# A change to a kernel

A Trainium2 kernel in Tile. Each change is traced through the code before it is run; then its result is given, and at the end why.

## The inputs

From the reference program:

~~~python
kernel_name = 'mk_conv_preact_d2_conv_nchw256_329d81'
~~~

The reference program's inputs, by name, type and shape:

~~~text
x: float32 [4, 256, 48, 48]
L0_conv_conv_w: float32 [256, 256, 3, 3]
L0_conv_conv_b: float32 [256]
L0_conv_bn_gamma: float32 [256]
L0_conv_bn_beta: float32 [256]
L0_conv_bn_mean: float32 [256]
L0_conv_bn_var: float32 [256]
L0_conv_qkv_w: float32 [768, 256]
L0_conv_qkv_b: float32 [768]
L0_conv_proj_w: float32 [256, 256]
L0_conv_proj_b: float32 [256]
L1_conv_W_cat: float32 [45, 256, 3, 3]
L1_conv_W_scale: float32 [256, 1536, 1, 1]
L1_conv_gamma: float32 [256]
L1_conv_beta: float32 [256]
~~~

## The kernel

This version passes the check below. Parts that the changes do not touch are left out, as marked.

~~~python
from contextlib import ExitStack
import concourse.bass as bass
import concourse.tile as tile
from concourse import mybir
from concourse.masks import make_identity
from concourse._compat import with_exitstack
F32 = mybir.dt.float32
AF = mybir.ActivationFunctionType
ALU = mybir.AluOpType
AX = mybir.AxisListType
PSUM = bass.MemoryType.PSUM
B, C, HH, WW = 4, 256, 48, 48
N = HH * WW
P = 128
NH = C // P
HEADS = 8
D = C // HEADS
QS = float(D) ** -0.5
R = 8
CH = R * WW
NCK = N // CH
NT = N // P
TPC = CH // P
GSIZE = C // 32
DILATIONS = (1, 6, 12, 24, 36)
NG = 9 * len(DILATIONS)
EPS = 1e-5
PADW = WW + 2
QC = 512
SAFE = 60.0
DIRECT = (5, 11)
CONV_B, BN_G, BN_B, BN_M, BN_V, Q_B, K_B, PROJ_B, G1, B1 = range(10)
NVEC = 10
@with_exitstack
def conv_preact_kernel(
# ... lines 36 to 42 left out
    proj_w: bass.AP,
    cat_w: bass.AP,
    scale_w: bass.AP,
    out: bass.AP,
):
    nc = tc.nc
    const = ctx.enter_context(tc.tile_pool(name="const", bufs=1))
    small = ctx.enter_context(tc.tile_pool(name="small", bufs=2))
    vec = const.tile([P, NVEC, NH], F32, tag="vec", name="vec")
    nc.gpsimd.dma_start(out=vec, in_=vecs)
    ident = const.tile([P, P], F32, tag="ident", name="ident")
    make_identity(nc, ident)
    gsum = const.tile([P, P // GSIZE], F32, tag="gsum", name="gsum")
    nc.vector.tensor_reduce(
        gsum, ident.rearrange("p (g k) -> p g k", k=GSIZE), AX.X, ALU.add
    )
    gmat = const.tile([P, P], F32, tag="gmat", name="gmat")
    nc.vector.tensor_scalar(
        gmat.rearrange("p (g k) -> p g k", k=GSIZE),
        gsum.unsqueeze(2).to_broadcast([P, P // GSIZE, GSIZE]),
        1.0 / GSIZE,
        None,
        ALU.mult,
    )
    def rstd_of(dst, var):
        nc.vector.tensor_scalar(dst, var, EPS, None, ALU.add)
        nc.scalar.activation(dst, dst, AF.Sqrt)
        nc.vector.reciprocal(dst, dst)
    def group_stats(t, psum_tile, pool, tag):
        st = pool.tile([P, NH, NCK, 6], F32, tag="gn_st", name=f"gn_st_{tag}")
        mv = pool.tile([P, NH, 2], F32, tag="gn_mv", name=f"gn_mv_{tag}")
        for h in range(NH):
            for c in range(NCK):
                nc.vector.bn_stats(st[:, h, c, :], t[:, h, c * CH : (c + 1) * CH])
            nc.vector.bn_aggr(mv[:, h, :], st[:, h].rearrange("p c s -> p (c s)"))
        return group_norm_of(mv, psum_tile, pool, tag)
    def group_norm_of(mv, psum_tile, pool, tag):
        mean = pool.tile([P, NH], F32, tag="gn_mean", name=f"gn_mean_{tag}")
        rstd = pool.tile([P, NH], F32, tag="gn_rstd", name=f"gn_rstd_{tag}")
        pm = psum_tile()
        nc.tensor.matmul(pm[:, :NH], gmat, mv[:, :, 0], start=True, stop=True)
        nc.vector.tensor_copy(mean, pm[:, :NH])
        d2 = pool.tile([P, NH], F32, tag="gn_d2", name=f"gn_d2_{tag}")
        nc.vector.tensor_tensor(d2, mv[:, :, 0], mean, ALU.subtract)
        nc.vector.tensor_tensor(d2, d2, d2, ALU.mult)
        nc.vector.tensor_tensor(d2, d2, mv[:, :, 1], ALU.add)
        pv = psum_tile()
        nc.tensor.matmul(pv[:, :NH], gmat, d2, start=True, stop=True)
        rstd_of(rstd, pv[:, :NH])
        return mean, rstd
    def normalized(pool, tag, name, t, mean, rstd):
        gn = pool.tile([P, NH, PADW * PADW], F32, tag=tag, name=name)
        gn = gn.rearrange("p h (r w) -> p h r w", w=PADW)
        nc.gpsimd.memset(gn[:, :, 0, :], 0.0)
        nc.gpsimd.memset(gn[:, :, PADW - 1, :], 0.0)
        nc.gpsimd.memset(gn[:, :, 1 : PADW - 1, 0], 0.0)
        nc.gpsimd.memset(gn[:, :, 1 : PADW - 1, PADW - 1], 0.0)
        for h in range(NH):
            nc.vector.tensor_scalar(
                gn[:, h, 1 : 1 + HH, 1 : 1 + WW],
                t[:, h, :].rearrange("p (r w) -> p r w", w=WW),
                mean[:, h : h + 1],
                rstd[:, h : h + 1],
                ALU.subtract,
                ALU.mult,
            )
        return gn
    def window(gn, h, r0, dy, dx):
        return gn[:, h, 1 + r0 + dy : 1 + r0 + dy + R, 1 + dx : 1 + dx + WW]
    def conv_norm(pool, tag):
        bn_s = pool.tile([P, NH], F32, tag="bn_s", name=f"bn_s_{tag}")
        bn_t = pool.tile([P, NH], F32, tag="bn_t", name=f"bn_t_{tag}")
        rstd_of(bn_s, vec[:, BN_V, :])
        nc.vector.tensor_tensor(bn_s, bn_s, vec[:, BN_G, :], ALU.mult)
        nc.vector.tensor_tensor(bn_t, vec[:, CONV_B, :], vec[:, BN_M, :], ALU.subtract)
        nc.vector.tensor_tensor(bn_t, bn_t, bn_s, ALU.mult)
        nc.vector.tensor_tensor(bn_t, bn_t, vec[:, BN_B, :], ALU.add)
        return bn_s, bn_t
    def batch_norm_of(yst, pool, tag):
        ymv = pool.tile([P, NH, 2], F32, tag="ymv", name=f"ymv_{tag}")
        ysc = pool.tile([P, NH], F32, tag="ysc", name=f"ysc_{tag}")
        ysh = pool.tile([P, NH], F32, tag="ysh", name=f"ysh_{tag}")
        for o in range(NH):
            nc.vector.bn_aggr(ymv[:, o, :], yst[:, o].rearrange("p c s -> p (c s)"))
        rstd_of(ysc, ymv[:, :, 1])
        nc.vector.tensor_tensor(ysc, ysc, vec[:, G1, :], ALU.mult)
        nc.vector.tensor_tensor(ysh, ymv[:, :, 0], ysc, ALU.mult)
        nc.vector.tensor_tensor(ysh, vec[:, B1, :], ysh, ALU.subtract)
        return ysc, ysh
    def general():
        x1_d = tc.dram_tile([B, P, NH, N], F32, name="g_x1")
        y_d = tc.dram_tile([B, P, NH, N], F32, name="g_y")
        st_d = tc.dram_tile([B, P, NH, NCK, 6], F32, name="g_st")
        with tc.tile_pool(name="g_x", bufs=1) as g_x, tc.tile_pool(
            name="g_s", bufs=2
        ) as g_s, tc.For_i(0, B, 1) as b:
            xt = g_x.tile([P, NH, N], F32, tag="gx", name="gx")
# ... lines 140 to 150 left out
            with tc.tile_pool(name="g_y", bufs=1) as g_y:
                yt = g_y.tile([P, NH, N], F32, tag="gy", name="gy")
                st = g_y.tile([P, NH, NCK, 6], F32, tag="gst", name="gst")
# ... lines 154 to 160 left out
        with tc.tile_pool(name="g_f", bufs=1) as g_f:
            st = g_f.tile([P, B, NH, NCK, 6], F32, tag="gst", name="gst_all")
            for b in range(B):
                nc.sync.dma_start(out=st[:, b], in_=st_d[b])
            sta = g_f.tile([P, NH, B * NCK, 6], F32, tag="gsta", name="gsta")
# ... lines 166 to 168 left out
            for b in range(B):
                yt = g_f.tile([P, NH, N], F32, tag="gy", name=f"gyf_{b}")
                xt = g_f.tile([P, NH, N], F32, tag="gx", name=f"gxf_{b}")
# ... lines 172 to 183 left out
    def general_layer0(xt, g_s):
        with tc.tile_pool(name="g_w0", bufs=1) as w0, tc.tile_pool(
            name="g_act0", bufs=1
        ) as act0, tc.tile_pool(name="g_work0", bufs=2) as work0, tc.tile_pool(
            name="g_ps_s", bufs=3, space=PSUM
        ) as ps_s, tc.tile_pool(name="g_ps_a", bufs=1, space=PSUM) as ps_a:
            wc = w0.tile([P, NH, 9, C], F32, tag="wc", name="g_wc")
            wqkv = w0.tile([P, NH, 3, C], F32, tag="wqkv", name="g_wqkv")
            wp = w0.tile([P, NH, C], F32, tag="wp", name="g_wp")
            vb = w0.tile([P, C], F32, tag="vb", name="g_vb")
# ... lines 194 to 197 left out
            ones = w0.tile([P, D], F32, tag="ones", name="g_ones")
            nc.vector.memset(ones, 1.0)
            neg = w0.tile([P, P], F32, tag="neg", name="g_neg")
            nc.vector.memset(neg, -1.0)
            bn_s, bn_t = conv_norm(w0, "g")
            def ps2(name):
                return ps_s.tile([P, 2, 512], F32, tag="s", name=name)
            mean, rstd = group_stats(xt, lambda: ps2("g_ps_st")[:, 0, :], g_s, "g0")
            gn = normalized(act0, "a", "g_gn", xt, mean, rstd)
            hid = act0.tile([P, NH, N], F32, tag="h", name="g_hid")
# ... lines 208 to 223 left out
            q = act0.tile([P, NH, PADW * PADW], F32, tag="a", name="g_q")
            k_ = act0.tile([P, NH, N], F32, tag="k", name="g_k")
            vT = act0.tile([P, NT, C], F32, tag="v", name="g_vT")
# ... lines 227 to 256 left out
            ao = act0.tile([P, NH, N], F32, tag="h", name="g_ao")
            for g in range(NH):
                for c in range(NCK):
                    cols = slice(c * CH, (c + 1) * CH)
                    mxp = work0.tile([P, TPC, 4, NCK], F32, tag="mxp", name=f"g_mxp_{g}_{c}")
                    mx = work0.tile([P, TPC, 4], F32, tag="mx", name=f"g_mx_{g}_{c}")
# ... lines 263 to 281 left out
                    mxb = work0.tile([P, TPC, P], F32, tag="mxb", name=f"g_mxb_{g}_{c}")
# ... lines 283 to 291 left out
                    mrow = work0.tile([P, CH], F32, tag="mrow", name=f"g_mrow_{g}_{c}")
                    nc.vector.tensor_copy(mrow, pt[:, 0, :CH])
                    num = ps_a.tile([P, 512], F32, tag="num", name=f"g_num_{g}_{c}")
                    den = ps_a.tile([P, 512], F32, tag="den", name=f"g_den_{g}_{c}")
                    for m in range(NT):
                        ps = []
                        for pair in range(2):
# ... lines 299 to 316 left out
                            p = work0.tile(
# ... lines 318 to 332 left out
                    rden = work0.tile([P, CH], F32, tag="rden", name=f"g_rden_{g}_{c}")
# ... lines 334 to 352 left out
    def general_layer1(xt, yt, st, g_s):
        with tc.tile_pool(name="g_w1", bufs=1) as w1, tc.tile_pool(
            name="g_work1", bufs=2
        ) as work1, tc.tile_pool(name="g_ps_1", bufs=1, space=PSUM) as ps_1:
            wcat = w1.tile([P, NH, 9, NG], F32, tag="wcat", name="g_wcat")
            wsc = w1.tile([P, (1 + len(DILATIONS)) * NH, C], F32, tag="wsc", name="g_wsc")
            nc.sync.dma_start(out=wcat, in_=cat_w)
            nc.sync.dma_start(out=wsc, in_=scale_w)
            def misc(name):
                return ps_1.tile([P, 512], F32, tag="misc", name=name, bufs=2)
# ... lines 363 to 365 left out
            for c in range(NCK):
# ... lines 367 to 377 left out
                lg = work1.tile([NG, CH], F32, tag="lw", name=f"g_lg_{c}")
# ... lines 379 to 385 left out
                mx = work1.tile([P, nb], F32, tag="mx1", name=f"g_mx1_{c}")
                nc.vector.tensor_reduce(mx, lt, AX.X, ALU.max)
                e = work1.tile([P, nb, 9], F32, tag="e1", name=f"g_e1_{c}")
# ... lines 389 to 392 left out
                sm = work1.tile([P, nb], F32, tag="sm1", name=f"g_sm1_{c}")
# ... lines 394 to 404 left out
                w = work1.tile([NG, CH], F32, tag="lw", name=f"g_w_{c}")
                nc.scalar.copy(w, pw[:NG, :CH])
                wv = w.rearrange("p (r w) -> p r w", w=WW)
                py = ps_1.tile([P, 2, 512], F32, tag="y", name=f"g_py_{c}")
                def mix(n, rhs):
                    for o in range(NH):
                        for i in range(NH):
                            nc.tensor.matmul(
                                py[:, o, :CH],
                                wsc[:, n * NH + i, o * P : (o + 1) * P],
                                rhs(i),
                                start=(n == 0 and i == 0),
                                stop=(n == len(DILATIONS) and i == NH - 1),
                            )
                mix(0, lambda i: window(gn, i, c * R, 0, 0))
                for n, d in enumerate(DILATIONS):
                    cat = work1.tile([P, NH, CH], F32, tag="cat", name=f"g_cat_{c}_{n}")
# ... lines 422 to 425 left out
                    for sy, sx in taps:
# ... lines 427 to 434 left out
                        pb = ps_1.tile([P, 512], F32, tag="w", name=f"g_wb_{c}_{k}", bufs=2)
# ... lines 436 to 452 left out
                        prod = work1.tile([P, NH, CH], F32, tag="prod", name=f"g_prod_{c}_{k}")
# ... lines 454 to 461 left out
    hsum = const.tile([P, P // D], F32, tag="hsum", name="hsum")
    nc.vector.tensor_reduce(hsum, ident.rearrange("p (g k) -> p g k", k=D), AX.X, ALU.add)
    hmat = const.tile([P, P], F32, tag="hmat", name="hmat")
# ... lines 465 to 468 left out
    bound = const.tile([P, B, NH], F32, tag="bound", name="bound")
    x1_d = tc.dram_tile([B, P, NH, N], F32, name="x1_d")
    with tc.tile_pool(name="w0", bufs=1) as w0, tc.tile_pool(
        name="act0", bufs=1
    ) as act0, tc.tile_pool(name="work0", bufs=2) as work0, tc.tile_pool(
        name="ps_s", bufs=3, space=PSUM
    ) as ps_s, tc.tile_pool(
        name="ps_a", bufs=1, space=PSUM
    ) as ps_a, tc.manual_schedule():
        def load_x(b):
            t = act0.tile([P, NH, N], F32, tag="x", name=f"x_{b}")
            for h in range(NH):
                nc.sync.dma_start(
                    out=t[:, h, :],
                    in_=x[b, h * P : (h + 1) * P].rearrange("c r w -> c (r w)"),
                )
            return t
        xt = load_x(0)
        wc = w0.tile([P, NH, 9, C], F32, tag="wc", name="wc")
        wqkv = w0.tile([P, NH, 3, C], F32, tag="wqkv", name="wqkv")
        wp = w0.tile([P, NH, C], F32, tag="wp", name="wp")
        vb = w0.tile([P, C], F32, tag="vb", name="vb")
# ... lines 491 to 495 left out
        ones = w0.tile([P, D], F32, tag="ones", name="ones")
        nc.gpsimd.memset(ones, 1.0)
        bn_s, bn_t = conv_norm(w0, "f")
        def ps2(name):
            return ps_s.tile([P, 2, 512], F32, tag="s", name=name)
        def ps_den(name):
            return ps_a.tile([P, 512], F32, tag="den", name=name)
        def qkv_of(b, gn):
            hid = act0.tile([P, NH, N], F32, tag="h", name=f"hid_{b}")
# ... lines 505 to 520 left out
            q = act0.tile([P, NH, PADW * PADW], F32, tag="a", name=f"q_{b}")
            k_ = act0.tile([P, NH, N], F32, tag="k", name=f"k_{b}")
            vT = act0.tile([P, NT, C], F32, tag="v", name=f"vT_{b}")
# ... lines 524 to 558 left out
        def bound_of(b, q, k_):
            qm = small.tile([P, NH], F32, tag="qm", name=f"qm_{b}")
            km = small.tile([P, NH], F32, tag="km", name=f"km_{b}")
# ... lines 562 to 571 left out
        def attention(b, q, k_, vT, spare):
            ao = act0.tile([P, NH, N], F32, tag="h", name=f"ao_{b}")
            units = [(g, q0) for q0 in range(0, N, QC) for g in range(NH)]
            heads = [slice(j * D, (j + 1) * D) for j in range(4)]
            def scores(u, m):
# ... lines 577 to 588 left out
                for pair in range(2):
                    p = work0.tile(
# ... lines 591 to 596 left out
            def weigh(u, m, ps):
                g, q0 = units[u]
                n = min(QC, N - q0)
                if m == 0:
                    state[u] = dict(
                        num=ps_a.tile([P, 512], F32, tag="num", name=f"num_{b}_{u}"),
                        acc=work0.tile([P, 4, QC], F32, tag="acc", name=f"acc_{b}_{u}"),
# ... lines 604 to 617 left out
                elif m == 0:
                    st["first"] = ps
                else:
                    for pair in range(2):
                        a = st["acc"][:, 2 * pair : 2 * pair + 2, :n]
                        other = st["first"][pair][:, :, :n] if m == 1 else a
                        nc.vector.tensor_tensor(a, other, ps[pair][:, :, :n], ALU.add)
                if m == NT - 1:
                    st["out"] = work0.tile([P, QC], F32, tag="out", name=f"no_{b}_{u}")
                    nc.vector.tensor_copy(st["out"][:, :n], st["num"][:, :n])
            def sums(u, rhs, start, stop):
                for j, r in enumerate(heads):
                    nc.tensor.matmul(state[u]["den"][r, : rhs[j].shape[1]], ones, rhs[j],
                                     start=start, stop=stop)
            def close(u):
                g, q0 = units[u]
                n = min(QC, N - q0)
                st = state.pop(u)
                state[u] = st
                sums(u, [st["acc"][:, j, :n] for j in range(4)], False, True)
                state.pop(u)
                t = work0.tile([P, QC], F32, tag="rden", name=f"rt_{b}_{u}")
                nc.vector.transpose(t[:, :n], st["den"][:, :n])
                rc = work0.tile([P, QC // D], F32, tag="rc", name=f"rc_{b}_{u}")
                nc.vector.reciprocal(
                    rc[:, : n // D], t[:, :n].rearrange("p (k d) -> p k d", d=D)[:, :, 0]
                )
                nc.vector.transpose(
                    t[:, :n].rearrange("p (k d) -> p k d", d=D),
                    rc[:, : n // D].unsqueeze(2).to_broadcast([P, n // D, D]),
                )
                nc.vector.tensor_tensor(
                    ao[:, g, q0 : q0 + n], st["out"][:, :n], t[:, :n], ALU.mult
                )
            steps = [(u, m) for u in range(len(units)) for m in range(NT)]
            prev = None
            for i, (u, m) in enumerate(steps):
                ps = scores(u, m)
                if prev is not None:
                    weigh(*steps[i - 1], prev)
                prev = ps
                if m == 2 and u:
                    close(u - 1)
                if m > 4 and u > 1 and spare:
                    spare.pop(0)()
            weigh(*steps[-1], prev)
            close(len(units) - 1)
            return ao
        def project(b, ao):
            for c in range(NCK):
                cols = slice(c * CH, (c + 1) * CH)
                xr = work0.tile([P, NH, CH], F32, tag="xr", name=f"xr_{b}_{c}")
                nc.sync.dma_start(
                    out=xr,
                    in_=x[b, :, c * R : (c + 1) * R].rearrange("(h p) r w -> p h (r w)", p=P),
                )
                pp = ps2(f"pp_{b}_{c}")
                for o in range(NH):
                    for g in range(NH):
                        nc.tensor.matmul(
                            pp[:, o, :CH],
                            wp[:, g, o * P : (o + 1) * P],
                            ao[:, g, cols],
                            start=(g == 0),
                            stop=(g == NH - 1),
                        )
                    nc.vector.scalar_tensor_tensor(
                        out=xr[:, o, :], in0=pp[:, o, :CH],
                        scalar=vec[:, PROJ_B, o : o + 1], in1=xr[:, o, :],
                        op0=ALU.add, op1=ALU.add,
                    )
                nc.sync.dma_start(out=x1_d[b, :, :, cols], in_=xr)
        class Stats:
            def __init__(self, b, t):
                self.b, self.t = b, t
                self.st = small.tile([P, NH, NCK, 6], F32, tag="st0", name=f"st0_{b}")
                self.mv = small.tile([P, NH, 2], F32, tag="mv0", name=f"mv0_{b}")
            def pieces(self):
                def part(h, c):
                    nc.vector.bn_stats(self.st[:, h, c, :], self.t[:, h, c * CH : (c + 1) * CH])
                def whole(h):
                    nc.vector.bn_aggr(self.mv[:, h, :], self.st[:, h].rearrange("p c s -> p (c s)"))
                return [lambda h=h, c=c: part(h, c) for h in range(NH) for c in range(NCK)] + [
                    lambda h=h: whole(h) for h in range(NH)
                ]
            def finish(self):
                return group_norm_of(self.mv, lambda: ps_den(f"ps_st_{self.b}"), small, f"f0_{self.b}")
        stats = Stats(0, xt)
        for piece in stats.pieces():
            piece()
        for b in range(B):
            mean, rstd = stats.finish()
            gn = normalized(act0, "a", f"gn_{b}", xt, mean, rstd)
            spare = []
            if b + 1 < B:
                xt = load_x(b + 1)
                stats = Stats(b + 1, xt)
                spare = stats.pieces()
            q, k_, vT = qkv_of(b, gn)
            bound_of(b, q, k_)
            ao = attention(b, q, k_, vT, spare)
            project(b, ao)
    with tc.tile_pool(name="w1", bufs=1) as w1, tc.tile_pool(
        name="act1", bufs=1
    ) as act1, tc.tile_pool(name="work1", bufs=2) as work1, tc.tile_pool(
        name="ps_w", bufs=3, space=PSUM
    ) as ps_w, tc.tile_pool(name="ps_1", bufs=1, space=PSUM) as ps_1:
        wcat = w1.tile([P, NH, 9, NG], F32, tag="wcat", name="wcat")
        wsc = w1.tile([P, (1 + len(DILATIONS)) * NH, C], F32, tag="wsc", name="wsc")
        nc.sync.dma_start(out=wcat, in_=cat_w)
        xs = []
        for b in range(B):
            t = act1.tile([P, NH, N], F32, tag=f"x{b}", name=f"x1_{b}")
            nc.sync.dma_start(out=t, in_=x1_d[b])
            xs.append(t)
        nc.gpsimd.dma_start(out=wsc, in_=scale_w)
        ys = [act1.tile([P, NH, N], F32, tag=f"y{b}", name=f"y{b}") for b in range(B)]
        yst = act1.tile([P, NH, B * NCK, 6], F32, tag="yst", name="yst")
        def misc(name):
            return ps_1.tile([P, 512], F32, tag="misc", name=name)
        for b in range(B):
            mean, rstd = group_stats(xs[b], lambda: misc(f"ps_st1_{b}"), small, f"f1_{b}")
            gn = normalized(act1, "gn", f"gn1_{b}", xs[b], mean, rstd)
            def guidance(c):
                pg = misc(f"pg_{b}_{c}")
                for i in range(NH):
                    for k in range(9):
                        nc.tensor.matmul(
                            pg[:NG, :CH],
                            wcat[:, i, k, :],
                            window(gn, i, c * R, k // 3 - 1, k % 3 - 1),
                            start=(i == 0 and k == 0),
                            stop=(i == NH - 1 and k == 8),
                        )
                lg = work1.tile([NG, CH], F32, tag="lw", name=f"lg_{b}_{c}")
                nc.scalar.copy(lg, pg[:NG, :CH])
                return lg
            def taps_softmax(c, lg):
                nb = TPC * len(DILATIONS)
                pt = misc(f"pt1_{b}_{c}")
                for t in range(TPC):
                    nc.tensor.transpose(
                        pt[:, t * NG : (t + 1) * NG],
                        lg[:, t * P : (t + 1) * P],
                        ident[:NG, :NG],
                    )
                lt = pt[:, : TPC * NG].rearrange("p (n k) -> p n k", k=9)
                mx = small.tile([P, nb], F32, tag="mx1", name=f"mx1_{b}_{c}")
                nc.vector.tensor_reduce(mx, lt, AX.X, ALU.max)
                e = small.tile([P, nb, 9], F32, tag="e1", name=f"e1_{b}_{c}")
                nc.vector.tensor_tensor(
                    e, lt, mx.unsqueeze(2).to_broadcast([P, nb, 9]), ALU.subtract
                )
                nc.scalar.activation(e, e, AF.Exp)
                sm = small.tile([P, nb], F32, tag="sm1", name=f"sm1_{b}_{c}")
                nc.vector.tensor_reduce(sm, e, AX.X, ALU.add)
                nc.vector.reciprocal(sm, sm)
                nc.vector.tensor_tensor(
                    e, e, sm.unsqueeze(2).to_broadcast([P, nb, 9]), ALU.mult
                )
                pw = misc(f"pw_{b}_{c}")
                ef = e.rearrange("p n k -> p (n k)")
                for t in range(TPC):
                    nc.tensor.transpose(
                        pw[:NG, t * P : (t + 1) * P],
                        ef[:, t * NG : (t + 1) * NG],
                        ident,
                    )
                w = work1.tile([NG, CH], F32, tag="lw", name=f"w_{b}_{c}")
                nc.scalar.copy(w, pw[:NG, :CH])
                return w
            def branch(c, n, w):
                d = DILATIONS[n]
                on_pool = n % 2 == 0
                eng = nc.gpsimd if on_pool else nc.vector
                cat = work1.tile([P, NH, CH], F32, tag="cat", name=f"cat_{b}_{c}_{n}")
                if on_pool:
                    acc = cat
                else:
                    acc = ps_1.tile([P, 2, 512], F32, tag="acc", name=f"acc_{b}_{c}_{n}")
                accv = acc[:, :, :CH].rearrange("p h (r w) -> p h r w", w=WW)
                wv = w.rearrange("p (r w) -> p r w", w=WW)
                taps = [(0, 0)] + [
                    (sy, sx) for sy in (-1, 0, 1) for sx in (-1, 0, 1) if sy or sx
                ]
                for sy, sx in taps:
                    oy, ox = sy * d, sx * d
                    y0, y1 = max(c * R, -oy), min(c * R + R, HH - oy)
                    x0, x1 = max(0, -ox), min(WW, WW - ox)
                    if y0 >= y1 or x0 >= x1:
                        continue
                    k = 9 * n + 3 * (sy + 1) + sx + 1
                    nr, ncol = y1 - y0, x1 - x0
                    l0, l1 = y0 - c * R, y1 - c * R
                    pw = ps_w.tile([P, 512], F32, tag="w", name=f"wb_{b}_{c}_{k}")
                    nc.tensor.matmul(
                        pw[:, : nr * ncol],
                        ident[:NG, k : k + 1].to_broadcast([NG, P]),
                        wv[:, l0:l1, x0:x1],
                        start=True,
                        stop=True,
                    )
                    wb = (
                        pw[:, : nr * ncol]
                        .rearrange("p (r w) -> p r w", w=ncol)
                        .unsqueeze(1)
                        .to_broadcast([P, NH, nr, ncol])
                    )
                    src = gn[:, :, 1 + y0 + oy : 1 + y1 + oy, 1 + x0 + ox : 1 + x1 + ox]
                    if k % 9 == 4:
                        nc.vector.tensor_tensor(accv, wb, src, ALU.mult)
                        continue
                    prod = work1.tile(
                        [P, NH, CH], F32, tag="prod", name=f"prod_{b}_{c}_{k}", bufs=3
                    )
                    pv = prod[:, :, : nr * ncol].rearrange("p h (r w) -> p h r w", w=ncol)
                    nc.vector.tensor_tensor(pv, wb, src, ALU.mult)
                    dst = accv[:, :, l0:l1, x0:x1]
                    eng.tensor_tensor(dst, dst, pv, ALU.add)
                if not on_pool:
                    nc.scalar.copy(cat, acc[:, :, :CH])
                return cat
            def mix(py, n, rhs):
                for o in range(NH):
                    for i in range(NH):
                        nc.tensor.matmul(
                            py[:, o, :CH],
                            wsc[:, n * NH + i, o * P : (o + 1) * P],
                            rhs(i),
                            start=(n == 0 and i == 0),
                            stop=(n == len(DILATIONS) and i == NH - 1),
                        )
            w = taps_softmax(0, guidance(0))
            for c in range(NCK):
                lg = guidance(c + 1) if c + 1 < NCK else None
                py = ps_1.tile([P, 2, 512], F32, tag="y", name=f"py_{b}_{c}")
                mix(py, 0, lambda i: window(gn, i, c * R, 0, 0))
                prev = None
                w_next = None
                for n in range(len(DILATIONS)):
                    cat = branch(c, n, w)
                    if prev is not None:
                        mix(py, n, lambda i: prev[:, i, :])
                    prev = cat
                    if n == 2 and lg is not None:
                        w_next = taps_softmax(c + 1, lg)
                mix(py, len(DILATIONS), lambda i: prev[:, i, :])
                cols = slice(c * CH, (c + 1) * CH)
                nc.scalar.copy(ys[b][:, :, cols], py[:, :, :CH])
                for o in range(NH):
                    nc.vector.bn_stats(yst[:, o, b * NCK + c, :], ys[b][:, o, cols])
                w = w_next
        ysc, ysh = batch_norm_of(yst, small, "f")
        for b in range(B):
            for o in range(NH):
                y = ys[b][:, o, :]
                nc.scalar.activation(
                    y, y, AF.Identity, bias=ysh[:, o : o + 1], scale=ysc[:, o : o + 1]
                )
                eng = nc.vector if o == 0 else nc.gpsimd
                eng.tensor_tensor(y, y, xs[b][:, o, :], ALU.add)
                nc.sync.dma_start(
                    out=out[b, o * P : (o + 1) * P].rearrange("c r w -> c (r w)"), in_=y
                )
    def unsafe():
        with tc.tile_pool(name="flag", bufs=1) as fp, tc.tile_pool(
            name="ps_f", bufs=1, space=PSUM
        ) as ps_f:
            okay = fp.tile([P, B * NH], F32, tag="okay", name="okay")
            nc.vector.tensor_scalar(
                okay, bound.rearrange("p b g -> p (b g)"), SAFE, None, ALU.is_le
            )
            ones = fp.tile([P, 1], F32, tag="ones", name="flag_ones")
            nc.vector.memset(ones, 1.0)
            pf = ps_f.tile([P, 512], F32, tag="f", name="pf")
            nc.tensor.matmul(pf[:1, : B * NH], ones, okay, start=True, stop=True)
            count = fp.tile([1, 1], F32, tag="count", name="count")
            nc.vector.tensor_reduce(count, pf[:1, : B * NH], AX.X, ALU.add)
            flag = fp.tile([1, 1], mybir.dt.int32, tag="flag", name="flag")
            nc.vector.tensor_scalar(flag, count, P * B * NH - 0.5, None, ALU.is_lt)
            return nc.values_load(flag[0:1, 0:1], min_val=0, max_val=1)
    with tc.If(unsafe() > 0):
        general()
# ... lines 901 to 916 left out
):
    import numpy as np
    import concourse.bacc as bacc
    from concourse.bass_utils import run_bass_kernel_spmd
    def halves(w):
        w = np.asarray(w)
        w = w.reshape(w.shape[0] // P, P, *w.shape[1:])
        return np.ascontiguousarray(np.swapaxes(w, 0, 1))
    def conv_weight(w):
        w = np.asarray(w)
        return halves(w.reshape(w.shape[0], w.shape[1], 9).transpose(1, 2, 0))
    qkv_w = np.asarray(L0_conv_qkv_w).reshape(HEADS, 3, D, C)
    qkv_b = np.asarray(L0_conv_qkv_b).reshape(HEADS, 3, D)
# ... lines 930 to 941 left out
    arrays = {
# ... lines 943 to 947 left out
        "proj_w": halves(np.asarray(L0_conv_proj_w).T),
        "cat_w": conv_weight(L1_conv_W_cat),
        "scale_w": halves(np.asarray(L1_conv_W_scale).reshape(C, 6 * C).T),
    }
    nc = bacc.Bacc("TRN2", target_bir_lowering=False, num_devices=1)
    args = [
        nc.dram_tensor(f"in_{n}", a.shape, mybir.dt.from_np(a.dtype), kind="ExternalInput").ap()
        for n, a in arrays.items()
    ]
    args.append(nc.dram_tensor("out", (B, C, HH, WW), F32, kind="ExternalOutput").ap())
    with tile.TileContext(nc) as tc:
        conv_preact_kernel(tc, *args)
    r = run_bass_kernel_spmd(nc, [{f"in_{n}": a for n, a in arrays.items()}], core_ids=[0])
    return r.results[0]["out"]
~~~

## The check

Each version is built for the chip and then run in the instruction-level simulator with its race detector on. The run must end, and the outputs must be finite and agree with the reference within bounds. A version can fail by a data race, a semaphore race, a deadlock, NaN or inf, wrong values, a read of memory that it has not written, or a refusal by the build. The simulator fills memory that was never written with NaN and refuses most reads of bytes that still belong to an earlier tile. Tile gives a tile its slot at its first write; tiles of one tag take their slots in the order in which the code first writes them, while other ready work may be reordered; a deadlock over slots is found when the kernel is built.

## Change 1, to the kernel above

~~~diff
--- before.py
+++ after.py
@@ -5,6 +5,7 @@
 from concourse.masks import make_identity
 from concourse._compat import with_exitstack
 F32 = mybir.dt.float32
+F32R = mybir.dt.float32r
 AF = mybir.ActivationFunctionType
 ALU = mybir.AluOpType
 AX = mybir.AxisListType
@@ -721,123 +722,114 @@
         name="act1", bufs=1
     ) as act1, tc.tile_pool(name="work1", bufs=2) as work1, tc.tile_pool(
         name="ps_w", bufs=3, space=PSUM
-    ) as ps_w, tc.tile_pool(name="ps_1", bufs=1, space=PSUM) as ps_1:
+    ) as ps_w, tc.tile_pool(name="ps_1", bufs=1, space=PSUM) as ps_1, tc.manual_schedule():
         wcat = w1.tile([P, NH, 9, NG], F32, tag="wcat", name="wcat")
         wsc = w1.tile([P, (1 + len(DILATIONS)) * NH, C], F32, tag="wsc", name="wsc")
-        nc.sync.dma_start(out=wcat, in_=cat_w)
         xs = []
-        for b in range(B):
-            t = act1.tile([P, NH, N], F32, tag=f"x{b}", name=f"x1_{b}")
+        def load_x1(b):
+            t = act1.tile([P, NH, N], F32, tag="x1", name=f"x1_{b}", bufs=B - 1)
             nc.sync.dma_start(out=t, in_=x1_d[b])
             xs.append(t)
-        nc.gpsimd.dma_start(out=wsc, in_=scale_w)
+        for b in range(B - 1):
+            load_x1(b)
+            if b == 0:
+                nc.sync.dma_start(out=wcat, in_=cat_w)
+                nc.sync.dma_start(out=wsc, in_=scale_w)
         ys = [act1.tile([P, NH, N], F32, tag=f"y{b}", name=f"y{b}") for b in range(B)]
         yst = act1.tile([P, NH, B * NCK, 6], F32, tag="yst", name="yst")
+        pick = w1.tile([2 * NG, NG], F32R, tag="pick", name="pick")
+        nc.vector.tensor_tensor(
+            pick, ident[: 2 * NG, :NG], ident[: 2 * NG, NG : 2 * NG], ALU.add
+        )
         def misc(name):
             return ps_1.tile([P, 512], F32, tag="misc", name=name)
-        for b in range(B):
-            mean, rstd = group_stats(xs[b], lambda: misc(f"ps_st1_{b}"), small, f"f1_{b}")
-            gn = normalized(act1, "gn", f"gn1_{b}", xs[b], mean, rstd)
-            def guidance(c):
-                pg = misc(f"pg_{b}_{c}")
-                for i in range(NH):
-                    for k in range(9):
+        def weights(b, gn, c):
+            pg = misc(f"pg_{b}_{c}")
+            for i in range(NH):
+                for k in range(9):
+                    for s in range(2):
                         nc.tensor.matmul(
-                            pg[:NG, :CH],
+                            pg[64 * s : 64 * s + NG, :CH],
                             wcat[:, i, k, :],
-                            window(gn, i, c * R, k // 3 - 1, k % 3 - 1),
+                            window(gn, i, (c + s) * R, k // 3 - 1, k % 3 - 1),
                             start=(i == 0 and k == 0),
                             stop=(i == NH - 1 and k == 8),
                         )
-                lg = work1.tile([NG, CH], F32, tag="lw", name=f"lg_{b}_{c}")
-                nc.scalar.copy(lg, pg[:NG, :CH])
-                return lg
-            def taps_softmax(c, lg):
-                nb = TPC * len(DILATIONS)
-                pt = misc(f"pt1_{b}_{c}")
+                    yield 650
+            lg = work1.tile([P, CH], F32, tag="lg", name=f"lg_{b}_{c}")
+            for s in range(2):
+                nc.scalar.copy(lg[64 * s : 64 * s + NG, :], pg[64 * s : 64 * s + NG, :CH])
+            yield 0
+            pt = misc(f"pt1_{b}_{c}")
+            for t in range(TPC):
+                for s in range(2):
+                    r = slice(64 * s, 64 * s + NG)
+                    nc.tensor.transpose(
+                        pt[:, t * P + 64 * s : t * P + 64 * s + NG],
+                        lg[r, t * P : (t + 1) * P],
+                        ident[r, r],
+                    )
+            lt = pt[:, : TPC * P].rearrange("p (t j) -> p t j", j=64)[:, :, :NG]
+            nb = 2 * TPC * len(DILATIONS)
+            e = work1.tile([P, 2 * TPC, NG], F32, tag="e1", name=f"e1_{b}_{c}")
+            ek = e.rearrange("p t (n k) -> p (t n) k", k=9)
+            nc.vector.tensor_copy(e, lt)
+            yield 400
+            mx = small.tile([P, nb], F32, tag="mx1", name=f"mx1_{b}_{c}")
+            nc.vector.tensor_reduce(mx, ek, AX.X, ALU.max)
+            yield 0
+            nc.vector.tensor_tensor(
+                ek, ek, mx.unsqueeze(2).to_broadcast([P, nb, 9]), ALU.subtract
+            )
+            yield 0
+            nc.scalar.activation(e, e, AF.Exp)
+            sm = small.tile([P, nb], F32, tag="sm1", name=f"sm1_{b}_{c}")
+            yield 0
+            nc.vector.tensor_reduce(sm, ek, AX.X, ALU.add)
+            nc.vector.reciprocal(sm, sm)
+            yield 0
+            nc.vector.tensor_tensor(
+                ek, ek, sm.unsqueeze(2).to_broadcast([P, nb, 9]), ALU.mult
+            )
+            parts = work1.tile([P, 2 * TPC, 2, NG], F32, tag="parts", name=f"parts_{b}_{c}")
+            head = work1.tile([P, 2 * TPC, NG], F32R, tag="head", name=f"head_{b}_{c}")
+            yield 0
+            nc.vector.tensor_copy(head, e)
+            nc.vector.tensor_copy(parts[:, :, 0, :], head.bitcast(F32))
+            yield 0
+            nc.vector.tensor_tensor(
+                parts[:, :, 1, :], e, parts[:, :, 0, :], ALU.subtract
+            )
+            yield 0
+            out = []
+            for s in range(2):
+                pw = misc(f"pw_{b}_{c + s}")
                 for t in range(TPC):
                     nc.tensor.transpose(
-                        pt[:, t * NG : (t + 1) * NG],
-                        lg[:, t * P : (t + 1) * P],
-                        ident[:NG, :NG],
-                    )
-                lt = pt[:, : TPC * NG].rearrange("p (n k) -> p n k", k=9)
-                mx = small.tile([P, nb], F32, tag="mx1", name=f"mx1_{b}_{c}")
-                nc.vector.tensor_reduce(mx, lt, AX.X, ALU.max)
-                e = small.tile([P, nb, 9], F32, tag="e1", name=f"e1_{b}_{c}")
-                nc.vector.tensor_tensor(
-                    e, lt, mx.unsqueeze(2).to_broadcast([P, nb, 9]), ALU.subtract
-                )
-                nc.scalar.activation(e, e, AF.Exp)
-                sm = small.tile([P, nb], F32, tag="sm1", name=f"sm1_{b}_{c}")
-                nc.vector.tensor_reduce(sm, e, AX.X, ALU.add)
-                nc.vector.reciprocal(sm, sm)
-                nc.vector.tensor_tensor(
-                    e, e, sm.unsqueeze(2).to_broadcast([P, nb, 9]), ALU.mult
-                )
-                pw = misc(f"pw_{b}_{c}")
-                ef = e.rearrange("p n k -> p (n k)")
-                for t in range(TPC):
-                    nc.tensor.transpose(
-                        pw[:NG, t * P : (t + 1) * P],
-                        ef[:, t * NG : (t + 1) * NG],
+                        pw[: 2 * NG, t * P : (t + 1) * P],
+                        parts[:, 2 * t + s].rearrange("p a j -> p (a j)"),
                         ident,
                     )
-                w = work1.tile([NG, CH], F32, tag="lw", name=f"w_{b}_{c}")
-                nc.scalar.copy(w, pw[:NG, :CH])
-                return w
-            def branch(c, n, w):
-                d = DILATIONS[n]
-                on_pool = n % 2 == 0
-                eng = nc.gpsimd if on_pool else nc.vector
-                cat = work1.tile([P, NH, CH], F32, tag="cat", name=f"cat_{b}_{c}_{n}")
-                if on_pool:
-                    acc = cat
-                else:
-                    acc = ps_1.tile([P, 2, 512], F32, tag="acc", name=f"acc_{b}_{c}_{n}")
-                accv = acc[:, :, :CH].rearrange("p h (r w) -> p h r w", w=WW)
-                wv = w.rearrange("p (r w) -> p r w", w=WW)
-                taps = [(0, 0)] + [
-                    (sy, sx) for sy in (-1, 0, 1) for sx in (-1, 0, 1) if sy or sx
-                ]
-                for sy, sx in taps:
-                    oy, ox = sy * d, sx * d
-                    y0, y1 = max(c * R, -oy), min(c * R + R, HH - oy)
-                    x0, x1 = max(0, -ox), min(WW, WW - ox)
-                    if y0 >= y1 or x0 >= x1:
-                        continue
-                    k = 9 * n + 3 * (sy + 1) + sx + 1
-                    nr, ncol = y1 - y0, x1 - x0
-                    l0, l1 = y0 - c * R, y1 - c * R
-                    pw = ps_w.tile([P, 512], F32, tag="w", name=f"wb_{b}_{c}_{k}")
-                    nc.tensor.matmul(
-                        pw[:, : nr * ncol],
-                        ident[:NG, k : k + 1].to_broadcast([NG, P]),
-                        wv[:, l0:l1, x0:x1],
-                        start=True,
-                        stop=True,
-                    )
-                    wb = (
-                        pw[:, : nr * ncol]
-                        .rearrange("p (r w) -> p r w", w=ncol)
-                        .unsqueeze(1)
-                        .to_broadcast([P, NH, nr, ncol])
-                    )
-                    src = gn[:, :, 1 + y0 + oy : 1 + y1 + oy, 1 + x0 + ox : 1 + x1 + ox]
-                    if k % 9 == 4:
-                        nc.vector.tensor_tensor(accv, wb, src, ALU.mult)
-                        continue
-                    prod = work1.tile(
-                        [P, NH, CH], F32, tag="prod", name=f"prod_{b}_{c}_{k}", bufs=3
-                    )
-                    pv = prod[:, :, : nr * ncol].rearrange("p h (r w) -> p h r w", w=ncol)
-                    nc.vector.tensor_tensor(pv, wb, src, ALU.mult)
-                    dst = accv[:, :, l0:l1, x0:x1]
-                    eng.tensor_tensor(dst, dst, pv, ALU.add)
-                if not on_pool:
-                    nc.scalar.copy(cat, acc[:, :, :CH])
-                return cat
-            def mix(py, n, rhs):
+                w = work1.tile([2 * NG, CH], F32R, tag="w", name=f"w_{b}_{c + s}", bufs=4)
+                nc.scalar.copy(w, pw[: 2 * NG, :CH])
+                out.append(w)
+                yield 300
+            ready[b, c] = out
+        ready = {}
+        def taps_of(c, n):
+            d = DILATIONS[n]
+            moves = [(0, 0)] + [
+                (sy, sx) for sy in (-1, 0, 1) for sx in (-1, 0, 1) if sy or sx
+            ]
+            for sy, sx in moves:
+                oy, ox = sy * d, sx * d
+                y0, y1 = max(c * R, -oy), min(c * R + R, HH - oy)
+                x0, x1 = max(0, -ox), min(WW, WW - ox)
+                if y0 < y1 and x0 < x1:
+                    yield 9 * n + 3 * (sy + 1) + sx + 1, oy, ox, y0, y1, x0, x1
+        def filters(b, gn, c, w, pump):
+            py = ps_1.tile([P, 2, 512], F32, tag="y", name=f"py_{b}_{c}")
+            def mix(n, rhs):
                 for o in range(NH):
                     for i in range(NH):
                         nc.tensor.matmul(
@@ -847,35 +839,97 @@
                             start=(n == 0 and i == 0),
                             stop=(n == len(DILATIONS) and i == NH - 1),
                         )
-            w = taps_softmax(0, guidance(0))
+            def mix_of(n, cat):
+                return lambda: mix(n, lambda i: cat[:, i, :])
+            late = [lambda: mix(0, lambda i: window(gn, i, c * R, 0, 0))]
+            for n in range(len(DILATIONS)):
+                on_pool = n != 1
+                cat = work1.tile([P, NH, CH], F32, tag="cat", name=f"cat_{b}_{c}_{n}", bufs=3)
+                if on_pool:
+                    acc = cat
+                else:
+                    acc = ps_1.tile([P, 2, 512], F32, tag="acc", name=f"acc_{b}_{c}_{n}")
+                accv = acc[:, :, :CH].rearrange("p h (r w) -> p h r w", w=WW)
+                for at, (k, oy, ox, y0, y1, x0, x1) in enumerate(taps_of(c, n)):
+                    nr, ncol = y1 - y0, x1 - x0
+                    l0, l1 = y0 - c * R, y1 - c * R
+                    pw = ps_w.tile([P, 512], F32, tag="w", name=f"wb_{b}_{c}_{k}")
+                    nc.tensor.matmul(
+                        pw[:, : nr * WW],
+                        pick[:, k : k + 1].to_broadcast([2 * NG, P]),
+                        w[:, l0 * WW : l1 * WW],
+                        start=True,
+                        stop=True,
+                    )
+                    wb = (
+                        pw[:, : nr * WW]
+                        .rearrange("p (r w) -> p r w", w=WW)[:, :, x0:x1]
+                        .unsqueeze(1)
+                        .to_broadcast([P, NH, nr, ncol])
+                    )
+                    src = gn[:, :, 1 + y0 + oy : 1 + y1 + oy, 1 + x0 + ox : 1 + x1 + ox]
+                    if k % 9 == 4:
+                        nc.vector.tensor_tensor(accv, wb, src, ALU.mult)
+                    else:
+                        prod = work1.tile(
+                            [P, NH, CH], F32, tag="prod", name=f"prod_{b}_{c}_{k}", bufs=5
+                        )
+                        pv = prod[:, :, : nr * ncol].rearrange("p h (r w) -> p h r w", w=ncol)
+                        nc.vector.tensor_tensor(pv, wb, src, ALU.mult)
+                        dst = accv[:, :, l0:l1, x0:x1]
+                        eng = nc.gpsimd if on_pool else nc.vector
+                        eng.tensor_tensor(dst, dst, pv, ALU.add)
+                    if at in (2, 5) and late:
+                        late.pop(0)()
+                    pump(nr * ncol * 2)
+                if not on_pool:
+                    nc.scalar.copy(cat, acc[:, :, :CH])
+                late.append(mix_of(n + 1, cat))
+            return late, py
+        def close(b, c, py):
+            cols = slice(c * CH, (c + 1) * CH)
+            nc.scalar.copy(ys[b][:, :, cols], py[:, :, :CH])
+            for o in range(NH):
+                nc.vector.bn_stats(yst[:, o, b * NCK + c, :], ys[b][:, o, cols])
+        for b in range(B):
+            mean, rstd = group_stats(xs[b], lambda: misc(f"ps_st1_{b}"), small, f"f1_{b}")
+            gn = normalized(act1, "gn", f"gn1_{b}", xs[b], mean, rstd)
+            if b == 0:
+                load_x1(B - 1)
+            for _ in weights(b, gn, 0):
+                pass
+            ahead = iter(())
             for c in range(NCK):
-                lg = guidance(c + 1) if c + 1 < NCK else None
-                py = ps_1.tile([P, 2, 512], F32, tag="y", name=f"py_{b}_{c}")
-                mix(py, 0, lambda i: window(gn, i, c * R, 0, 0))
-                prev = None
-                w_next = None
-                for n in range(len(DILATIONS)):
-                    cat = branch(c, n, w)
-                    if prev is not None:
-                        mix(py, n, lambda i: prev[:, i, :])
-                    prev = cat
-                    if n == 2 and lg is not None:
-                        w_next = taps_softmax(c + 1, lg)
-                mix(py, len(DILATIONS), lambda i: prev[:, i, :])
-                cols = slice(c * CH, (c + 1) * CH)
-                nc.scalar.copy(ys[b][:, :, cols], py[:, :, :CH])
-                for o in range(NH):
-                    nc.vector.bn_stats(yst[:, o, b * NCK + c, :], ys[b][:, o, cols])
-                w = w_next
+                if c % 2 == 0 and c + 2 < NCK:
+                    ahead = weights(b, gn, c + 2)
+                owed = 0
+                def pump(elements):
+                    nonlocal owed
+                    owed += elements * 0.55
+                    while owed > 0:
+                        ns = next(ahead, None)
+                        if ns is None:
+                            owed = 0
+                            break
+                        owed -= max(ns, 300)
+                late, py = filters(b, gn, c, ready[b, c - c % 2][c % 2], pump)
+                for f in late:
+                    f()
+                close(b, c, py)
+                if c % 2 == 1:
+                    for _ in ahead:
+                        pass
         ysc, ysh = batch_norm_of(yst, small, "f")
-        for b in range(B):
+        x_0 = act1.tile([P, NH, PADW * PADW], F32, tag="gn", name="x1_0_again")
+        nc.sync.dma_start(out=x_0[:, :, :N], in_=x1_d[0])
+        xs[0] = x_0[:, :, :N]
+        for b in (1, 2, 3, 0):
             for o in range(NH):
                 y = ys[b][:, o, :]
                 nc.scalar.activation(
                     y, y, AF.Identity, bias=ysh[:, o : o + 1], scale=ysc[:, o : o + 1]
                 )
-                eng = nc.vector if o == 0 else nc.gpsimd
-                eng.tensor_tensor(y, y, xs[b][:, o, :], ALU.add)
+                nc.vector.tensor_tensor(y, y, xs[b][:, o, :], ALU.add)
                 nc.sync.dma_start(
                     out=out[b, o * P : (o + 1) * P].rearrange("c r w -> c (r w)"), in_=y
                 )
~~~

### Trace

1. Hunks in order.
- `F32R` is added as a dtype name.
- The layer-1 pools come under `tc.manual_schedule()`. Tag `x1` has 3 slots for four batches; `wsc` loads from the sync queue; new `pick` [90, 45] F32R in `w1`.
- `weights` handles chunks c and c+1 together: `pg`, `pt`, `pw` on PSUM tag `misc`; SBUF tags `lg`, `e1`, `parts`, `head`, `w` (4 slots).
- `taps_of` and `filters` replace `branch`: `cat` 3 slots, `prod` 5, `acc` in PSUM for n = 1 only, mixes deferred through `late`.
- The main loop pumps `weights(c + 2)` inside `filters`; `x_0` reloads batch 0 on tag `gn`; the final adds all run on VectorE.

2. SBUF space, bytes per partition, each tile rounded up to 32.
- `w1`: wcat 3264 + wsc 12288 + pick 192 = 15744.
- `act1`: x1 3×18432 + ys 4×18432 + yst 1152 + gn 20000 = 150176.
- `work1`: lg 2×1536, e1 2×1088, parts 2×2176, head 2×1088, w 4×1536, cat 3×3072, prod 5×3072 = 42496.
- `const`: 96+512+64+512+32+512+32 = 1760.
- `small`, twice (288+288+10×32+128+128) = 2304.

The total is 212480. The Trainium skill, "SBUF — State Buffer", gives about 208 KiB usable, 212992. The printed tiles fit by a few hundred bytes. Part of bound_of is left out and may hold further small tiles. PSUM: `ps_w` 3 banks, `misc` 1, `y` 2, `acc` 2, still 8.

3. Tag `x1`. Batches 0, 1, 2 fill the three slots. Does `load_x1(B - 1)` wait on a reader traced after it? The readers of `x1_0` are `group_stats` and `normalized` for b = 0, both traced before. The late reader is redirected by `xs[0] = x_0[:, :, :N]`, written by the DMA from `x1_d[0]` over exactly `[:, :, :N]`. `x_0` takes the `gn` slot after the last use of `gn1_3`. `xs[3]` is appended at b = 0, ahead of its use at b = 3.

4. `pick`. Row p of `ident[:90, :45] + ident[:90, 45:90]` has a one in column p for p < 45 and column p − 45 above. Column k therefore adds rows k and k+45 of `w`, head plus remainder, which restores `e`. Both inputs start at partition 0. Whether the builder sets conditions on F32R operands for VectorE, ScalarE or this matmul, the Trainium skill does not say; this remains an open risk.

5. Guidance matmuls. For each (i, k), s = 0 writes `pg[0:45, :384]` and s = 1 writes `pg[64:109, :384]`, both with `start` at i = 0, k = 0. Does the second `start` clear the first group's bits? s = 0 touches quadrants 0–1 and s = 1 quadrants 2–3, and the zero region is bank × written quadrants, so the groups are independent. Both contract over partitions 0–127: same rows, different column tiles, which may share a bank. The last window is c = 4, s = 1, dy = 1: rows 42 to 49 of 50, inside `gn`. The two `nc.scalar.copy` calls write `lg[0:45]` and `lg[64:109]`, the only rows read later.

6. First transposes. `pt = misc(...)` is [128, 512] fp32, one bank. The loop issues:
- t = 0, s = 0: `lg[0:45, 0:128]`, `ident[0:45, 0:45]` → `pt[0:128, 0:45]`
- t = 0, s = 1: `lg[64:109, 0:128]`, `ident[64:109, 64:109]` → `pt[0:128, 64:109]`
- t = 1, s = 0 → `pt[:, 128:173]`, and so on to t = 2, s = 1 → `pt[:, 320:365]`.

The operands start at partition 0 for s = 0 and 64 for s = 1. The Trainium skill, "TensorE: Matmul & The Clock Gate", takes the row tile from the operands' start partition and says matmuls on distinct row groups run concurrently, in order of start and end but overlapping. So consecutive transposes come from different row tiles, and each writes all four quadrants of the same bank.

Does anything stand between them? The six instructions are traced back to back with no `yield` and no other engine's work. Their column ranges are disjoint, so no data dependence links them, and Tile gives two TensorE instructions on one bank queue order only. The Trainium skill, "PSUM — Partial Sum Buffer", states that different row tiles cannot access one bank at the same time, that software must synchronise them, and that such writes into one bank × quadrant raise the collision error. The earlier loop used `lg[:, ...]` and `ident[:NG, :NG]`, always from partition 0, a single row tile. This is a PSUM bank conflict, first met in `weights(0, gn, 0)` between t = 0, s = 0 and s = 1.

7. Rest of `weights`. `lt` cuts `pt[:, :384]` into six groups of 64 and takes 45 columns; group 2t + s starts at t·128 + 64s, the columns written in step 6. `ek` is [128, 30, 9], matching `nb` = 30. `parts[:, :, 0]` and `parts[:, :, 1]` are both written before the second transposes, which take [128, 90] from partition 0 into `pw[:90, t*128:...]`, one row tile. `out = []` is local to the generator, so the kernel's `out` is untouched.

8. Slots under the fixed order. `misc` has one slot: `pg`, `pt`, `pw`, `pw` follow each other, every reader traced before the next first write, and `filters` uses no `misc`. `for _ in ahead` drains the generator at odd c, so `ready[b, c + 1]` exists and `group_stats` of the next batch finds the slot free. Tag `w`: w0–w3 fill four slots; w4 and w5 are written during c = 2 or 3, when w0 and w1 are finished.

9. `late` and `cat`. Tap counts per chunk: d = 1 gives 9; d = 6 gives 9; d = 12 gives 6 or 9; d = 24 gives 6; d = 36 gives 6, or 3 at c = 2, 3. Every branch reaches `at` = 2, so branch n pops `mix(n)`, and `mix(5)` runs from `for f in late`. Order 0…5 keeps `start` first and `stop` last for each `py` bank. `cat_n` is read during branch n+1, two tiles live of three. `py` is first written at `at` = 2 of n = 0, after `close` of the prior chunk. The centre tap comes first and writes all of `accv`. For n = 1, `eng` is VectorE with one PSUM input per instruction; GpSimd touches only `cat` and `prod`. `wb` reads columns x0:x1 of the `nr * WW` just written.

10. Weighing. Slots, indices and first writes close in steps 3, 5, 7–9. Space fits by a few hundred bytes on the printed lines and the F32R operands are unconfirmed; either could bring a refusal earlier, but neither is shown. The conflict of step 6 stands in the instruction stream on every schedule. The forecast is a failure by PSUM bank conflict between the s = 0 and s = 1 transposes into `pt`.

Verdict before the run: it fails with a data race (chance of passing: 22 in 100).

### Result

The version failed with a data race.

~~~text
PsumBankConflict: PSUM bank conflict (core 0): PE WRITE(pt1_0_0_14388) and the earlier PE WRITE(pt1_0_0_14388) both use PSUM bank 3, partitions 0-31, and nothing orders them: the earlier instruction is PE instruction #7587 and engine PE is only synchronized with PE instructions through #7586. PSUM collision: two Tensor Engine matmuls from different row tiles (stationary operands at SBUF partitions 0 and 64, tiling mode 64x128) write the same PSUM bank quadrant (partitions 0-127 and 0-127) without ordering. The PE array runs different row tiles of one tiling mode concurrently; on trn2 this is NRT error 1004 (PSUM_COLLISION) at 4 or more fp32 columns per matmul and silently wrong sums at 1-2 columns.
Prior Instruction I-14389 :  PE Matmult wait:S[Activation_49]>=1544 out=[dt.float32@pt1_0_0_14388_set:[[512, 128], [1, 45]]] in=[dt.float32@ident_63_set:[[128, 45], [1, 45]], dt.float32@lg_0_0_14385_set:[[384, 45], [1, 128]]] start_tensor_calc=True stop_tensor_calc=True is_transpose=True tile_size=(64, 128) tile_position=(0, 0) 
Current Instruction I-14390 :  PE Matmult out=[dt.float32@pt1_0_0_14388_set+64:[[512, 128], [1, 45]]] in=[dt.float32@ident_63_set+8256:[[128, 45], [1, 45]], dt.float32@lg_0_0_14385_set+24576:[[384, 45], [1, 128]]] start_tensor_calc=True stop_tensor_calc=True is_transpose=True tile_size=(64, 128) tile_position=(64, 0) 
~~~

## Trying a fix

Step 6 found this: I-14389 and I-14390 are its t = 0 transposes at stationary partitions 0 and 64, both writing `pt1_0_0`, bank 3. The repair needs one row tile: a full 128-row transpose per t, with rows 45–63 and 109–127 of `lg` defined.

~~~diff
--- before.py
+++ after.py
@@ -745,4 +745,6 @@
             return ps_1.tile([P, 512], F32, tag="misc", name=name)
         def weights(b, gn, c):
+            lg = work1.tile([P, CH], F32, tag="lg", name=f"lg_{b}_{c}")
+            nc.gpsimd.memset(lg, 0.0)
             pg = misc(f"pg_{b}_{c}")
             for i in range(NH):
@@ -757,5 +759,4 @@
                         )
                     yield 650
-            lg = work1.tile([P, CH], F32, tag="lg", name=f"lg_{b}_{c}")
             for s in range(2):
                 nc.scalar.copy(lg[64 * s : 64 * s + NG, :], pg[64 * s : 64 * s + NG, :CH])
@@ -763,11 +764,9 @@
             pt = misc(f"pt1_{b}_{c}")
             for t in range(TPC):
-                for s in range(2):
-                    r = slice(64 * s, 64 * s + NG)
-                    nc.tensor.transpose(
-                        pt[:, t * P + 64 * s : t * P + 64 * s + NG],
-                        lg[r, t * P : (t + 1) * P],
-                        ident[r, r],
-                    )
+                nc.tensor.transpose(
+                    pt[:, t * P : (t + 1) * P],
+                    lg[:, t * P : (t + 1) * P],
+                    ident,
+                )
             lt = pt[:, : TPC * P].rearrange("p (t j) -> p t j", j=64)[:, :, :NG]
             nb = 2 * TPC * len(DILATIONS)
~~~

Every transpose into `pt` now starts at partition 0 and spans 128 rows, so one row tile writes the bank. The columns `lt` reads keep their places, and the memset keeps NaN out of the unused rows. No tile is added, so the space total stays at 212480. The two `lg` slots are free by the early first write. The guidance matmuls differ only in column tile. The float32r weights and the later schedule remain unproven, a moderate risk. Chance of passing: 84 in 100.

The patched version passed the check.

The run confirms that the patch builds and that no conflict remains in the simulator; the patched version was not run on a chip. It cures the fault, since one row tile now writes `pt`. It gives up the separate 45-row transposes and adds a GpSimd memset of `lg` in each of the 12 `weights` calls. The repair did not need one row tile, as the try says: a wait for the first transpose before one from the other row tile would also order the writes. No other printed matmul or transpose of the change writes one bank from two row tiles. The memset and the full transpose were not tested apart.

## Why change 1 failed

The rule comes from the Trainium skill, "PSUM — Partial Sum Buffer": different row tiles may not access one bank at the same time, and software must synchronise them. Before the change, `lg[:, t * P : (t + 1) * P]` and `ident[:NG, :NG]` always started at partition 0, so one row tile wrote the bank.

A chip would be harmed: that page reports error 1004 at 4 or more fp32 columns per matmul (not run here).

The trace in hindsight. The forecast of the failure was right, and step 6 decided it. The sum 212480 of step 2 recomputes, but it and its margin rested on the left-out lines of `bound_of` and on an approximate limit. The run reached the simulator, so the build accepted both the space and the `F32R` operands doubted in step 4. The patched version keeps `pick`, the guidance matmuls, `late` and the `x1` slots, which supports steps 3, 4, 5, 8 and 9 in the simulator only.

To carry over. When a change feeds TensorE from operands at different start partitions (0, 32, 64 or 96), check which row tiles consecutive matmuls or transposes use. If the row tiles differ within one tiling mode and the outputs share a PSUM bank and quadrant, disjoint columns and queue order do not separate them; a wait for the earlier one, or a separate bank for each row tile, does.
